# A change to a kernel

A Trainium2 kernel in Tile for eight cores. Each change is traced through the code before it is run; then its result is given, and at the end why.

## The inputs

From the reference program:

~~~python
kernel_name = 'mk_xattn_seq_d2_seqx_r4_add196'
~~~

The reference program's inputs, by name, type and shape, before any split over the cores:

~~~text
x: bfloat16 [8, 256, 320]
ctx_2048: bfloat16 [8, 256, 512]
fside_S_0: bfloat16 [256]
L0_xattn_Wq: bfloat16 [320, 320]
L0_xattn_Wk: bfloat16 [320, 512]
L0_xattn_Wv: bfloat16 [320, 512]
L0_xattn_Wk_ip: bfloat16 [320, 512]
L0_xattn_Wv_ip: bfloat16 [320, 512]
L0_xattn_Wo: bfloat16 [320, 320]
L0_xattn_bo: bfloat16 [320]
L1_xattn_W_q: bfloat16 [320, 320]
L1_xattn_W_k: bfloat16 [512, 320]
L1_xattn_W_v: bfloat16 [512, 320]
L1_xattn_W_k_ip: bfloat16 [512, 320]
L1_xattn_W_v_ip: bfloat16 [512, 320]
L1_xattn_W_out: bfloat16 [320, 320]
L1_xattn_b_out: bfloat16 [320]
~~~

## The kernel

This version passes the check below.

~~~python
import concourse.bass as bass
import concourse.tile as tile
from concourse import mybir
from concourse.replica_groups import get_cc_xor_peer_info
F32 = mybir.dt.float32
BF = mybir.dt.bfloat16
U32 = mybir.dt.uint32
ALU = mybir.AluOpType
ACTF = mybir.ActivationFunctionType
AX = mybir.AxisListType
H, D, C, E, S, P = 20, 16, 320, 512, 256, 128
CB = 3
T0 = 77
T1 = 252
SCALE = 0.25
LIM = 0
def input_shard_spec():
    b = (("core_a", "core_b", "hbm"), None, None)
    rows = (("core_a", "core_b", "hbm"), None)
    return {"x": b, "ctx_2048": b, "L0_xattn_Wv": rows, "L0_xattn_Wv_ip": rows}
def kernel(tc: tile.TileContext, ins: dict, outs: list) -> None:
    nc = tc.nc
    PE, V, A, G = nc.tensor, nc.vector, nc.scalar, nc.gpsimd
    out = outs[0]
    x_in = ins["x"][0]
    ctx_in = ins["ctx_2048"][0]
    with (
        tc.tile_pool(name="sb", bufs=1) as sb,
        tc.tile_pool(name="wk", bufs=2) as wk,
        tc.tile_pool(name="zp", bufs=4) as zp,
        tc.tile_pool(name="sl", bufs=1) as sl,
        tc.tile_pool(name="psc", bufs=4, space=bass.MemoryType.PSUM) as psc,
        tc.tile_pool(name="ppv", bufs=1, space=bass.MemoryType.PSUM) as ppv,
        tc.tile_pool(name="pgen", bufs=3, space=bass.MemoryType.PSUM) as pgen,
    ):
        uid = [0]
        def T(shape, dt=BF, name=None):
            uid[0] += 1
            return sb.tile(shape, dt, name=name or f"t{uid[0]}")
        def gen(shape, dt=F32):
            return pgen.tile(shape, dt, tag="g", name="g")
        def copy(eng, o, i):
            if eng is A:
                A.activation(out=o, in_=i, func=ACTF.Copy)
            else:
                eng.tensor_copy(out=o, in_=i)
        def zero(eng, ap):
            eng.memset(ap.bitcast(U32), 0)
        ctx_sb = T([P, 2, E], name="ctx_sb")
        x_sb = T([P, 2, 384], name="x_sb")
        raw = {}
        for nm in ("Wk", "Wk_ip", "Wq", "Wo"):
            raw[nm] = T([P, CB, 384 if nm in ("Wq", "Wo") else E], name="raw_" + nm)
        rawV = T([P, E], name="rawV")
        mineV = T([P, 4, 2, 40], name="mineV")
        allV = T([P, 8, 4, 2, 40], name="allV")
        w0in = {nm: ins["L0_xattn_" + nm] for nm in raw}
        w1 = {}
        w1in = {}
        for nm in ("W_k", "W_q", "W_v", "W_k_ip", "W_v_ip", "W_out"):
            w1[nm] = T([P, CB if nm in ("W_q", "W_out") else 4, 384], name="w1_" + nm)
            w1in[nm] = ins["L1_xattn_" + nm]
        bo_c = T([P, CB], name="bo_c")
        sp_c = T([P, 2], name="sp_c")
        mip = T([P, C], name="mip")
        def ld0(eng, nm, part):
            w = w0in[nm].shape[1]
            if part == 0:
                eng.dma_start(out=raw[nm][:, 0, 0:w], in_=w0in[nm][0:128, :])
            elif part == 1:
                eng.dma_start(out=raw[nm][:, 1, 0:w], in_=w0in[nm][128:256, :])
                eng.dma_start(out=raw[nm][0:64, 2, 0:w], in_=w0in[nm][256:320, :])
            else:
                eng.dma_start(out=raw[nm][:, 0:2, 0:w], in_=w0in[nm][0:256, :].rearrange("(j p) e -> p j e", p=P))
                eng.dma_start(out=raw[nm][0:64, 2, 0:w], in_=w0in[nm][256:320, :])
        def ld1(eng, nm):
            t = w1[nm]
            if nm in ("W_q", "W_out"):
                eng.dma_start(out=t[:, 0:2, 0:C], in_=w1in[nm][0:256, :].rearrange("(j p) e -> p j e", p=P))
                eng.dma_start(out=t[0:64, 2, 0:C], in_=w1in[nm][256:320, :])
            else:
                eng.dma_start(out=t[:, :, 0:C], in_=w1in[nm].rearrange("(j p) e -> p j e", p=P))
        wz = T([P, 512], name="wz")
        ident = T([P, P], name="ident")
        par = T([P, 2], F32, name="par")
        zero(V, x_sb[:, :, C:384])
        V.memset(ident[:], 1.0)
        zero(V, wz[:])
        G.affine_select(out=ident[:], in_=ident[:], compare_op=ALU.is_equal, fill=0.0, base=0,
                        pattern=[[-1, P]], channel_multiplier=1)
        m8f = T([P, 8], F32, name="m8f")
        V.memset(m8f[:], 1.0)
        G.affine_select(out=m8f[:], in_=m8f[:], compare_op=ALU.is_ge, fill=0.0, base=0,
                        pattern=[[-16, 8]], channel_multiplier=1)
        G.affine_select(out=m8f[:], in_=m8f[:], compare_op=ALU.is_ge, fill=0.0, base=15,
                        pattern=[[16, 8]], channel_multiplier=-1)
        V.tensor_reduce(out=par[:], in_=m8f[:].rearrange("p (a b) -> p b a", b=2), axis=AX.X, op=ALU.add)
        zero(V, raw["Wq"][:, :, C:384])
        zero(V, rawV[:])
        zero(V, raw["Wo"][64:128, 2, 0:C])
        zero(V, raw["Wo"][:, :, C:384])
        A.preload_act_table_set("natural_log_exp_and_others")
        for nm in w1:
            G.memset(w1[nm][:, :, C:384].bitcast(U32), 0)
            if nm in ("W_q", "W_out"):
                G.memset(w1[nm][64:128, 2, 0:C].bitcast(U32), 0)
        nc.sync.dma_start(out=ctx_sb[:], in_=ctx_in.rearrange("(j p) e -> p j e", p=P))
        A.dma_start(out=x_sb[:, :, 0:C], in_=x_in.rearrange("(j p) e -> p j e", p=P))
        ld0(nc.sync, "Wq", 0)
        ld0(A, "Wk", 0)
        ld0(nc.sync, "Wk_ip", 0)
        nc.sync.dma_start(out=rawV[0:40, :], in_=ins["L0_xattn_Wv"][:, :])
        nc.sync.dma_start(out=rawV[64:104, :], in_=ins["L0_xattn_Wv_ip"][:, :])
        ld0(nc.sync, "Wk", 1)
        ld0(nc.sync, "Wk_ip", 1)
        ld0(nc.sync, "Wq", 1)
        with nc.allow_non_contiguous_dma("tiny vectors"):
            bo2 = ins["L0_xattn_bo"]
            nc.sync.dma_start(out=bo_c[:, 0:2], in_=bo2[0:256].rearrange("(j p) -> p j", p=P))
            nc.sync.dma_start(out=bo_c[0:64, 2:3], in_=bo2[256:320].rearrange("(j p) -> p j", p=64))
            nc.sync.dma_start(out=sp_c[:], in_=ins["fside_S_0"][:].rearrange("(j p) -> p j", p=P))
        ld0(nc.sync, "Wo", 2)
        for nm in ("W_k", "W_q", "W_v", "W_k_ip", "W_v_ip", "W_out"):
            ld1(nc.sync, nm)
        G.memset(mip[:].bitcast(U32), 0)
        nc.sync.dma_start(out=mip[96:97, :], in_=ins["L1_xattn_b_out"][:].rearrange("(a c) -> a c", a=1))
        mk = T([P, 3], F32, name="mk")
        G.memset(mk[:], 1.0)
        G.affine_select(out=mk[:, 0:1], in_=mk[:, 0:1], compare_op=ALU.is_ge, fill=0.0, base=T0 - 1,
                        pattern=[[0, 1]], channel_multiplier=-1)
        G.affine_select(out=mk[:, 1:2], in_=mk[:, 1:2], compare_op=ALU.is_ge, fill=0.0, base=-T0,
                        pattern=[[0, 1]], channel_multiplier=1)
        G.affine_select(out=mk[:, 2:3], in_=mk[:, 2:3], compare_op=ALU.is_ge, fill=0.0, base=T1 - 129,
                        pattern=[[0, 1]], channel_multiplier=-1)
        mk_t, mk_i, mk_1 = mk[:, 0:1], mk[:, 1:2], mk[:, 2:3]
        bo_z = bo_c
        G.memset(bo_c[64:128, 2:3], 0.0)
        VA0 = T([P, H, 34], name="VA0")
        VB0 = T([P, H, 17], name="VB0")
        G.memset(VB0[:, :, 16:17], 1.0)
        G.tensor_copy(out=VA0[:, :, 16], in_=mk_t.to_broadcast([P, H]))
        G.tensor_copy(out=VA0[:, :, 33], in_=mk_i.to_broadcast([P, H]))
        O0 = [T([P, 2, 24, D], name=f"O0_{i}") for i in range(2)]
        O1 = [T([P, 24, D], name=f"O1_{i}") for i in range(2)]
        for i in range(2):
            G.memset(O0[i][:, :, H:24, :].bitcast(U32), 0)
            G.memset(O1[i][:, H:24, :].bitcast(U32), 0)
        ones = T([P, P], name="ones")
        G.memset(ones[:], 1.0)
        mk1b = T([P, 1], name="mk1b")
        G.tensor_copy(out=mk1b[:], in_=mk_1)
        V1 = T([P, 2, H, 21], name="V1")
        G.memset(V1[:, 0, :, 16:17], 1.0)
        G.tensor_copy(out=V1[:, 1, :, 16], in_=mk_1.to_broadcast([P, H]))
        kT1 = T([P, CB, S], name="kT1")
        G.memset(kT1[:, :, T1:S].bitcast(U32), 0)
        pTt = [T([P, P], name=f"pTt{i}") for i in range(2)]
        for i in range(2):
            G.memset(pTt[i][:].bitcast(U32), 0)
            G.memset(pTt[i][96:97, :], 1.0)
        ctxT = T([P, 4, S], name="ctxT")
        xT = T([P, CB, S], name="xT")
        wT = {nm: T([P, CB if nm in ("Wq", "Wo") else 4, 384], name="T_" + nm) for nm in raw}
        def warm(n=5, alloc=None):
            wp = psc.tile([P, 512], F32, tag="sc", name="wp")
            for _ in range(n):
                PE.matmul(out=wp[:], lhsT=wz[:, 0:128], rhs=wz[:], start=True, stop=True)
        def big(shape, dt=F32):
            return psc.tile(shape, dt, tag="sc", name="scg")
        def tr_ctx(g, eng):
            ps = big([P, 2, S], BF)
            for e in range(2):
                for j in range(2):
                    PE.transpose(out=ps[:, e, j * 128:(j + 1) * 128], in_=ctx_sb[:, j, (2 * g + e) * 128:(2 * g + e + 1) * 128], identity=ident[:])
            copy(eng, ctxT[:, 2 * g:2 * g + 2, :], ps[:])
        def tr_x(eng):
            ps = big([P, CB, S], BF)
            for e in range(CB):
                for j in range(2):
                    PE.transpose(out=ps[:, e, j * 128:(j + 1) * 128], in_=x_sb[:, j, e * 128:(e + 1) * 128], identity=ident[:])
            copy(eng, xT[:], ps[:])
        def tr_w(nm, m0, m1, eng, alloc=gen):
            nb = wT[nm].shape[1]
            top = 384 if nm == "Wo" else C
            c0, c1 = m0 * 128, min(top, m1 * 128)
            ps = alloc([P, nb, c1 - c0], BF)
            for b in range(nb):
                for m in range(m0, m1):
                    n = min(128, top - m * 128)
                    PE.transpose(out=ps[:, b, m * 128 - c0:m * 128 - c0 + n], in_=raw[nm][0:n, m, b * 128:(b + 1) * 128], identity=ident[0:n, 0:n])
            copy(eng, wT[nm][:, :, c0:c1], ps[:])
        kT0 = T([P, CB, S], name="kT0")
        QP0 = T([P, CB, 2, S], name="QP0")
        G.memset(kT0[64:128, 2, :].bitcast(U32), 0)
        G.memset(QP0[64:128, 2, :, :].bitcast(U32), 0)
        def kt0(m, eng):
            ps = gen([P, S])
            n = min(128, C - m * 128)
            for (nm, lo, hi) in (("Wk", 0, T0), ("Wk_ip", T0, S)):
                for k in range(4):
                    PE.matmul(out=ps[0:n, lo:hi], lhsT=wT[nm][:, k, m * 128:m * 128 + n], rhs=ctxT[:, k, lo:hi], start=(k == 0), stop=(k == 3))
            copy(eng, kT0[0:n, m, :], ps[0:n])
        def pmask(eng, o, i, j):
            if eng is A:
                A.activation(out=o, in_=i, func=ACTF.Copy, scale=par[0:o.shape[0], j:j + 1])
            else:
                eng.tensor_scalar(out=o, in0=i, scalar1=par[0:o.shape[0], j:j + 1], scalar2=None, op0=ALU.mult)
        def qt0(m):
            ps = gen([P, S])
            n = min(128, C - m * 128)
            for k in range(CB):
                PE.matmul(out=ps[0:n], lhsT=wT["Wq"][:, k, m * 128:m * 128 + n], rhs=xT[:, k, :], start=(k == 0), stop=(k == CB - 1))
            for j in range(2):
                pmask(V, QP0[0:n, m, j, :], ps[0:n], j)
        def score(kT, QP, PT, b, units=None):
            units = units or range(4 if b < 2 else 2)
            pss = {i: psc.tile([P, 2, 2, 128], F32, tag="sc", name="sc") for i in units}
            for kt in range(2):
                for i in units:
                    rows = slice(32 * i, 32 * i + 32)
                    PE.matmul(out=pss[i][:, kt], lhsT=kT[rows, b, kt * 128:(kt + 1) * 128], rhs=QP[rows, b], start=True, stop=True,
                              tile_position=(32 * i, 0))
            for i in units:
                h = 8 * b + 2 * i
                A.activation(out=PT[:, :, h:h + 2, :], in_=pss[i][:], func=ACTF.Exp, scale=SCALE)
        def tr_v():
            ps = gen([P, 4, 128], BF)
            for k in range(4):
                PE.transpose(out=ps[:, k, :], in_=rawV[:, k * 128:(k + 1) * 128], identity=ident[:])
            V.tensor_copy(out=mineV[:], in_=ps[:].rearrange("p k (g c) -> p k g c", g=2)[:, :, :, 0:40])
        def proj_v(W, tb, alloc=gen):
            ps = alloc([P, H, D])
            for k in range(4):
                rhs = allV[:, :, k, W, :] if isinstance(W, int) else W[:, k, 0:C].rearrange("p (r j) -> p r j", r=8)
                PE.matmul(out=ps[:].rearrange("p h d -> p (h d)").rearrange("p (r j) -> p r j", r=8), lhsT=ctxT[:, k, tb * 128:(tb + 1) * 128], rhs=rhs,
                          start=(k == 0), stop=(k == 3))
            return ps
        def v0t():
            ps = proj_v(0, 0)
            V.tensor_scalar(out=VA0[:, :, 0:16], in0=ps[:], scalar1=mk_t, scalar2=None, op0=ALU.mult)
        def v0i(tb):
            ps = proj_v(1, tb)
            if tb == 0:
                V.tensor_scalar(out=VA0[:, :, 17:33], in0=ps[:], scalar1=mk_i, scalar2=None, op0=ALU.mult)
            else:
                copy(V, VB0[:, :, 0:16], ps[:])
        CK = [T([P, 100], F32, name=f"CK{i}") for i in range(2)]
        PTb = [T([P, 2, H, 128], name=f"PT{i}") for i in range(4)]
        QP1 = [T([P, CB, 2, 128], name=f"QP1_{i}") for i in range(2)]
        pvL0 = {}
        def S0(hf, b, units=None):
            score(kT0, QP0[:, :, :, hf * 128:(hf + 1) * 128], PTb[hf], b, units)
        def pv0(hf, g):
            i = 0 if g < 3 else 1
            if (hf, i) not in pvL0:
                pvL0[hf, i] = ppv.tile([P, 12, 34], F32, tag="pv", name="pv") if i == 0 else gen([P, 8, 34])
            pv = pvL0[hf, i]
            for h in range(4 * g, 4 * g + 4):
                hl = h - 12 * i
                PE.matmul(out=pv[:, hl, :], lhsT=PTb[hf][:, 0, h, :], rhs=VA0[:, h, :], start=True, stop=False)
                PE.matmul(out=pv[:, hl, 17:34], lhsT=PTb[hf][:, 1, h, :], rhs=VB0[:, h, :], start=False, stop=True)
        def norm0(hf, i, part=None):
            pv = pvL0[hf, i]
            n = 12 if i == 0 else 8
            hs = slice(12 * i, 12 * i + n)
            pvv = pv[:].rearrange("p h (g d) -> p h g d", g=2)
            rd = CK[hf][:, 24 * i:24 * i + 2 * n].rearrange("p (h g) -> p h g", g=2)
            if part != 1:
                V.reciprocal(out=rd, in_=pvv[:, :, :, 16])
            for sg in range(2 if part != 0 else 0):
                V.tensor_tensor(out=O0[hf][:, sg, hs, :], in0=pvv[:, :, sg, 0:16], in1=rd[:, :, sg:sg + 1].to_broadcast([P, n, 16]), op=ALU.mult)
        x1T = T([P, CB, S], name="x1T")
        xTb = T([P, CB, S], name="xTb")
        OTb = {}
        def out0a(hf, e=A):
            ps = gen([P, CB, 128])
            for cb in range(CB):
                for sg in range(2):
                    PE.matmul(out=ps[:, cb, :], lhsT=O0[hf][:, sg].rearrange("p h d -> p (h d)")[:, cb * 128:(cb + 1) * 128], rhs=ident[:], start=(sg == 0), stop=(sg == 1))
            OT = wk.tile([P, CB, 128], BF, tag="OT", name="OT")
            OTb[hf] = OT
            copy(e, OT[:], ps[:])
        def out0b(hf):
            s0 = hf * 128
            OT = OTb[hf]
            ps = gen([P, CB, 128])
            for m in range(CB):
                for k in range(CB):
                    PE.matmul(out=ps[:, m, :], lhsT=wT["Wo"][:, k, m * 128:(m + 1) * 128], rhs=OT[:, k, :], start=(k == 0), stop=(k == CB - 1))
            V.tensor_tensor(out=x1T[:, :, s0:s0 + 128], in0=ps[:], in1=xTb[:, :, s0:s0 + 128], op=ALU.add)
        def out0(hf):
            out0a(hf)
            out0b(hf)
        GA = T([P, 2, 128], name="GA")
        GC = T([P, 128], name="GC")
        sq = T([P, 4, 4], name="sq")
        rn = T([P, 4], F32, name="rn")
        Tm = T([P, 2, 4], F32, name="Tm")
        mh20 = T([P, H], F32, name="mh20")
        G.memset(mh20[:], -0.5)
        mh = mh20[:, 0:4]
        spf = T([P, 2], F32, name="spf")
        def ipnorm():
            G.tensor_tensor(out=sq[:], in0=ctxT[:, :, T1:S], in1=ctxT[:, :, T1:S], op=ALU.mult)
            ps = gen([P, 4])
            for k in range(4):
                PE.matmul(out=ps[:], lhsT=ones[:], rhs=sq[:, k, :], start=(k == 0), stop=(k == 3))
            V.tensor_scalar(out=rn[:], in0=ps[:], scalar1=1e-24, scalar2=None, op0=ALU.max)
            G.tensor_tensor(out=rn[:], in0=rn[:], in1=mh, op=ALU.pow)
            G.tensor_scalar(out=rn[:], in0=rn[:], scalar1=0.5, scalar2=None, op0=ALU.mult)
        def pool_prep():
            for cb in range(CB):
                G.tensor_tensor(out=xTb[:, cb, :], in0=xT[:, cb, :], in1=bo_c[:, cb:cb + 1].to_broadcast([P, S]), op=ALU.add)
            G.tensor_copy(out=spf[:], in_=sp_c[:])
        G.memset(GC[:, T1 - 128:128], 0.0)
        def gram(tb):
            ps = gen([P, S])
            for lo, hi in (((0, 128), (T1, S)) if tb == 0 else ((0, S),)):
                for k in range(4):
                    PE.matmul(out=ps[:, lo:hi], lhsT=ctxT[:, k, tb * 128:(tb + 1) * 128], rhs=ctxT[:, k, lo:hi], start=(k == 0), stop=(k == 3))
            if tb == 0:
                copy(A, GA[:, 0, :], ps[:, 0:128])
                V.tensor_copy(out=Tm[:, 0, :], in_=ps[:, T1:S])
            else:
                V.tensor_scalar(out=GA[:, 1, :], in0=ps[:, 0:128], scalar1=mk_1, scalar2=2.0, op0=ALU.mult, op1=ALU.mult)
                V.tensor_scalar(out=GC[:, 0:T1 - 128], in0=ps[:, 128:T1], scalar1=mk_1, scalar2=None, op0=ALU.mult)
                V.tensor_scalar(out=Tm[:, 1, :], in0=ps[:, T1:S], scalar1=mk_1, scalar2=None, op0=ALU.mult)
            G.tensor_tensor(out=V1[:, tb, :, 17:21], in0=Tm[:, tb:tb + 1, :].to_broadcast([P, H, 4]), in1=rn[:].unsqueeze(1).to_broadcast([P, H, 4]), op=ALU.mult)
        def kt1(m, eng):
            ps = gen([P, S])
            for k in range(4):
                PE.matmul(out=ps[:, 0:T1], lhsT=w1["W_k"][:, k, m * 128:(m + 1) * 128], rhs=ctxT[:, k, 0:T1], start=(k == 0), stop=(k == 3))
            copy(eng, kT1[:, m, 0:T1], ps[:, 0:T1])
        def v1(tb, eng, alloc=gen):
            ps = proj_v(w1["W_v"], tb, alloc)
            if tb == 0:
                copy(eng, V1[:, 0, :, 0:16], ps[:])
            elif eng is A:
                A.activation(out=V1[:, 1, :, 0:16], in_=ps[:], func=ACTF.Copy, scale=mk_1)
            else:
                eng.tensor_scalar(out=V1[:, 1, :, 0:16], in0=ps[:], scalar1=mk_1, scalar2=None, op0=ALU.mult)
        KI = T([P, CB, 8, 4], name="KI")
        VI = T([P, 384], name="VI")
        VId = VI[:].rearrange("p (k c) -> p k c", c=128)[:, :, 0:32].rearrange("p k (h n) -> p k h n", n=4)
        G.memset(VI[:].bitcast(U32), 0)
        def ipbd(W, t):
            ps = gen([P, CB, 4])
            for m in range(CB):
                for k in range(4):
                    PE.matmul(out=ps[:, m], lhsT=W[:, k, m * 128:(m + 1) * 128], rhs=ctxT[:, k, T1:S], start=(k == 0), stop=(k == 3))
            V.tensor_tensor(out=t, in0=ps[:].unsqueeze(2).to_broadcast([P, CB, 8, 4]),
                            in1=m8f[:].unsqueeze(1).unsqueeze(3).to_broadcast([P, CB, 8, 4]), op=ALU.mult)
        def mip_(alloc=gen, defer=False):
            ps = alloc([80, C])
            for k in range(CB):
                PE.matmul(out=ps[:], lhsT=VI[:, 96 * k:96 * k + 80], rhs=w1["W_out"][:, k, 0:C], start=(k == 0), stop=(k == CB - 1))
            if defer:
                return lambda: copy(V, mip[0:80, :], ps[:])
            copy(A, mip[0:80, :], ps[:])
        def q1(hf, e=V, defer=False):
            s0 = hf * 128
            pss = [gen([P, 128]), gen([P, 2, 128])]
            for m in range(CB):
                ps = pss[0][:] if m == 0 else pss[1][:, m - 1, :]
                for k in range(CB):
                    PE.matmul(out=ps, lhsT=w1["W_q"][:, k, m * 128:(m + 1) * 128], rhs=x1T[:, k, s0:s0 + 128], start=(k == 0), stop=(k == CB - 1))
            def m0():
                for j in range(2):
                    pmask(e if j else V, QP1[hf][:, 0, j, :], pss[0][:], j)
            def m1():
                for j in range(2):
                    pmask((A, V)[j], QP1[hf][:, 1:3, j, :], pss[1][:], j)
            if defer:
                return m0, m1
            m0()
            m1()
        y = [T([P, C], name=f"y{i}") for i in range(2)]
        every = [T([P, 7, C], name=f"every{i}") for i in range(2)]
        again = [T([P, 8, C], name=f"again{i}") for i in range(2)]
        fevery = T([1, 8, 2], name="fevery")
        fmine = T([1, 2], name="fmine")
        st = {}
        def S1(hf, b, units=None):
            score(kT1, QP1[hf], PTb[2 + hf], b, units)
        def ips(hf, alloc=gen):
            ps = alloc([P, 80])
            for k in range(CB):
                nh = min(8, H - 8 * k)
                o = ps[:, 32 * k:32 * k + 4 * nh].rearrange("p (i j n) -> p j i n", j=2, n=4)
                w = KI[:, k, 0:nh].rearrange("p (i j) n -> p j i n", j=2)
                for j in range(2):
                    PE.matmul(out=o[:, j], lhsT=QP1[hf][:, k, j, :], rhs=w[:, j], start=True, stop=True)
            t = wk.tile([P, H, 4], F32, tag="ips", name="ips")
            st["ips", hf] = t
            A.activation(out=t[:].rearrange("p h n -> p (h n)"), in_=ps[:], func=ACTF.Copy, scale=SCALE)
        def pv1(hf, g):
            if ("pv", hf) not in st:
                pvx = ppv.tile([P, 440], F32, tag="pv", name="pv") if hf == 0 else psc.tile([P, 440], F32, tag="sc", name="pv")
                st["pvx", hf] = pvx
                st["pv", hf] = pvx[:, 0:420].rearrange("p (h c) -> p h c", c=21)
                if hf == 0:
                    st["aux", hf] = pvx[:, 420:440]
            pv, PT = st["pv", hf], PTb[2 + hf]
            for h in range(4 * g, 4 * g + 4):
                for kt in range(2):
                    PE.matmul(out=pv[:, h, :], lhsT=PT[:, kt, h, :], rhs=V1[:, kt, h, :], start=(kt == 0), stop=(kt == 1))
        def gp(hf, g, ev, ev1=False, defer=False, mul=V, alloc=gen):
            hs = slice(4 * g, 4 * g + 4)
            PT = PTb[2 + hf]
            Z = zp.tile([P, 2, 4, 128], BF, tag="Z", name="Z")
            st["Z", hf, g] = Z
            p0 = PT[:, 0, hs, :]
            p1 = PT[:, 1, hs, :]
            y1 = gen([P, 4, 128])
            PE.matmul(out=y1[:], lhsT=GA[:, 0, :], rhs=p0, start=True, stop=False)
            PE.matmul(out=y1[:], lhsT=GA[:, 1, :], rhs=p1, start=False, stop=True)
            def z(i, y, p, via):
                if via:
                    yb = wk.tile([P, 4, 128], BF, tag="yb", name="yb")
                    copy(A, yb[:], y[:])
                    return lambda: (mul if i else V).tensor_tensor(out=Z[:, i], in0=yb[:], in1=p, op=ALU.mult)
                return lambda: V.tensor_tensor(out=Z[:, i], in0=y[:], in1=p, op=ALU.mult)
            z0 = z(0, y1, p0, ev1)
            if not defer and not ev1:
                z0()
            y2 = alloc([P, 4, 128])
            PE.matmul(out=y2[:], lhsT=GC[:], rhs=p1, start=True, stop=True)
            z1 = z(1, y2, p1, ev)
            def zs():
                if (hf, g) in PRE:
                    G.tensor_tensor(out=Z[:, 0], in0=Z[:, 0], in1=Z[:, 1], op=ALU.add)
            if defer:
                return z0, lambda: (z1(), zs())
            if ev1 and ev:
                z0()
            z1()
            if ev1 and not ev:
                z0()
            zs()
        PRE = ((0, 0), (0, 1), (0, 2), (0, 3))
        def red(hf, g):
            if hf == 1 and g == 0:
                st["aux", 1] = psc.tile([P, 20], F32, tag="sc", name="aux1")[:]
            Z, aux = st["Z", hf, g], st["aux", hf]
            nz = 1 if (hf, g) in PRE else 2
            for i in range(4):
                h = 4 * g + i
                for j in range(nz):
                    PE.matmul(out=aux[:, h:h + 1], lhsT=Z[:, j, i, :], rhs=ones[:, 0:1], start=(j == 0), stop=(j == nz - 1))
        def ip_tail(hf, f, ri):
            pb = wk.tile([P, H, 4], BF, tag="pb", name="pb")
            V.scalar_tensor_tensor(out=pb[:], in0=f[:], scalar=spf[:, hf:hf + 1], in1=ri[:].unsqueeze(2).to_broadcast([P, H, 4]), op0=ALU.mult, op1=ALU.mult)
            st["pb", hf] = pb
        def ip_T(hf):
            pb = st["pb", hf]
            ps = gen([P, 128], BF)
            st["pT", hf] = ps
            PE.transpose(out=ps[0:80, :], in_=pb[:].rearrange("p h n -> p (h n)"), identity=ident[:])
        def ip_C(hf, e=V):
            copy(e, pTt[hf][0:80, :], st["pT", hf][0:80, :])
        def out1a(hf, eng=V, defer=False):
            ps = gen([P, CB, 128], BF)
            for cb in range(CB):
                PE.transpose(out=ps[:, cb, :], in_=O1[hf][:].rearrange("p h d -> p (h d)")[:, cb * 128:(cb + 1) * 128], identity=ident[:])
            OT = wk.tile([P, CB, 128], BF, tag="OT", name="OT")
            OTb["1", hf] = OT
            if defer:
                return lambda: copy(eng, OT[:], ps[:])
            copy(eng, OT[:], ps[:])
        HALVES = ((0, 192), (192, C))
        def out1r(hf, alloc=gen):
            s0 = hf * 128
            yp = [alloc([P, 192]), alloc([P, 128])]
            st["yp", hf] = yp
            for i, (lo, hi) in enumerate(HALVES):
                for k in range(CB):
                    a, b = max(lo, k * 128), min(hi, k * 128 + 128)
                    if a < b:
                        PE.matmul(out=yp[i][:, a - lo:b - lo], lhsT=x1T[:, k, s0:s0 + 128], rhs=ident[:, a - k * 128:b - k * 128], start=(a == lo), stop=False)
        def out1w(hf):
            OT = OTb["1", hf]
            for i, (lo, hi) in enumerate(HALVES):
                for k in range(CB):
                    PE.matmul(out=st["yp", hf][i][:], lhsT=OT[:, k, :], rhs=w1["W_out"][:, k, lo:hi], start=False, stop=False)
        def out1b(hf):
            s0 = hf * 128
            OT = OTb["1", hf]
            yp = [gen([P, 192]), gen([P, 128])]
            st["yp", hf] = yp
            for i, (lo, hi) in enumerate(HALVES):
                for k in range(CB):
                    PE.matmul(out=yp[i][:], lhsT=OT[:, k, :], rhs=w1["W_out"][:, k, lo:hi], start=(k == 0), stop=False)
                for k in range(CB):
                    a, b = max(lo, k * 128), min(hi, k * 128 + 128)
                    if a < b:
                        PE.matmul(out=yp[i][:, a - lo:b - lo], lhsT=x1T[:, k, s0:s0 + 128], rhs=ident[:, a - k * 128:b - k * 128], start=False, stop=False)
        def out1d(hf):
            yp = st["yp", hf]
            for i, (lo, hi) in enumerate(((0, 192), (192, C))):
                PE.matmul(out=yp[i][:], lhsT=pTt[hf][:], rhs=mip[:, lo:hi], start=False, stop=True)
        def out1e(hf, e0, e1, dst=None):
            dst = dst or y[hf]
            for i, (lo, hi) in enumerate(((0, 192), (192, C))):
                copy((e0, e1)[i], dst[:, lo:hi], st["yp", hf][i][:])
        def out1c(hf, dst=None):
            out1d(hf)
            out1e(hf, A, V, dst)
        def den1a(hf):
            pv = st["pv", hf]
            d2e = wk.tile([P, H], F32, tag="d2e", name="d2e")
            st["d2e", hf] = d2e
            V.tensor_scalar(out=d2e[:], in0=pv[:, :, 16], scalar1=1e18, scalar2=1e-12, op0=ALU.min, op1=ALU.mult)
            A.activation(out=d2e[:], in_=d2e[:], func=ACTF.Square)
        def den1r(hf):
            V.reciprocal(out=CK[hf][:, 40:60], in_=st["pv", hf][:, :, 16])
        def den1o(hf, h0, h1):
            V.tensor_tensor(out=O1[hf][:, h0:h1, :], in0=st["pv", hf][:, h0:h1, 0:16],
                            in1=CK[hf][:, 40 + h0:40 + h1].unsqueeze(2).to_broadcast([P, h1 - h0, 16]), op=ALU.mult)
        def den1b(hf):
            den1r(hf)
            den1o(hf, 0, H)
        def sem1_steps(hf, pool=False):
            pv, aux = st["pv", hf], st["aux", hf]
            d2 = CK[hf][:, 80:100]
            V.scalar_tensor_tensor(out=d2, in0=aux[:, 0:20], scalar=2e18, in1=st["d2e", hf][:], op0=ALU.min, op1=ALU.max)
            rs = wk.tile([P, H], F32, tag="rs", name="rs")
            A.activation(out=rs[:], in_=d2, func=ACTF.Ln)
            A.activation(out=rs[:], in_=rs[:], func=ACTF.Exp, scale=-0.5)
            yield
            f = wk.tile([P, H, 4], F32, tag="f", name="f")
            V.tensor_tensor(out=f[:], in0=pv[:, :, 17:21], in1=rs[:].unsqueeze(2).to_broadcast([P, H, 4]), op=ALU.mult)
            def rest():
                (G if pool else V).tensor_tensor(out=f[:], in0=f[:], in1=st["ips", hf][:], op=ALU.add)
                A.activation(out=f[:], in_=f[:], func=ACTF.Exp)
            yield rest
            m = CK[hf][:, 60:80]
            if pool:
                pb = wk.tile([P, H, 4], BF, tag="pb", name="pb")
                st["pb", hf] = pb
                t = wk.tile([P, H, 2], F32, tag="t2", name="t2")
                G.tensor_tensor(out=t[:], in0=f[:, :, 0:2], in1=f[:, :, 2:4], op=ALU.add)
                G.tensor_tensor(out=m, in0=t[:, :, 0], in1=t[:, :, 1], op=ALU.add)
                G.tensor_scalar(out=f[:], in0=f[:], scalar1=spf[:, hf:hf + 1], scalar2=None, op0=ALU.mult)
                yield
                ri = wk.tile([P, H], F32, tag="ri", name="ri")
                V.reciprocal(out=ri[:], in_=m)
                G.tensor_tensor(out=pb[:], in0=f[:], in1=ri[:].unsqueeze(2).to_broadcast([P, H, 4]), op=ALU.mult)
                return
            V.tensor_reduce(out=m, in_=f[:], axis=AX.X, op=ALU.add)
            yield
            ri = wk.tile([P, H], F32, tag="ri", name="ri")
            V.reciprocal(out=ri[:], in_=m)
            yield
            ip_tail(hf, f, ri)
        bad = T([P, 200], name="bad")
        def check(hf, part):
            if part == 1:
                cl = wk.tile([P, 100], F32, tag="ck1", name="ck1")
                st["cl", hf] = cl
                G.tensor_scalar(out=cl[:], in0=CK[hf][:], scalar1=1e-18, scalar2=1e18, op0=ALU.max, op1=ALU.min)
            else:
                V.tensor_tensor(out=bad[:, hf * 100:hf * 100 + 100], in0=st["cl", hf][:], in1=CK[hf][:], op=ALU.not_equal)
        G.memset(fmine[:], 0.0)
        def flags():
            ps = gen([P, 200])
            PE.matmul(out=ps[:], lhsT=ones[:], rhs=bad[:], start=True, stop=True)
            cnt = T([P, 1], F32, name="cnt")
            junk = T([P, 200], name="junk")
            fl = T([1, 1], mybir.dt.int32, name="fl")
            A.activation(out=junk[:], in_=ps[:], func=ACTF.Copy, accum_out=cnt[:])
            A.activation(out=fl[:], in_=cnt[0:1, :], func=ACTF.Copy)
            A.activation(out=fmine[:, 0:1], in_=cnt[0:1, :], func=ACTF.Copy)
            return fl
        def slow_half(hf):
            s0 = hf * 128
            def ST(nm, shape, dt=BF):
                return sl.tile(shape, dt, tag="s_" + nm, name="s_" + nm)
            segA = ST("segA", [P, S])
            segB = ST("segB", [P, S])
            hsA = ST("hsA", [P, H])
            hsB = ST("hsB", [P, H])
            for t, base in ((hsA, 0), (hsB, -H)):
                G.memset(t[:], -1.0)
                G.affine_select(out=t[:], in_=t[:], compare_op=ALU.is_equal, fill=0.0, base=base,
                                pattern=[[-1, H]], channel_multiplier=1)
            QMs = ST("QM", [P, H, 128])
            M8 = ST("M8", [P, 8, 128])
            qs = ST("qs", [P, CB, 128])
            V.tensor_copy(out=M8[:], in_=m8f[:].unsqueeze(2).to_broadcast([P, 8, 128]))
            PTs = ST("PT", [P, 2, H, 128])
            M = ST("M", [P, 128])
            MT = ST("MT", [P, 128])
            MA = ST("MA", [P, H, 128])
            MB = ST("MB", [P, H, 128])
            def attn(kT, QP, segs):
                V.tensor_tensor(out=qs[:], in0=QP[:, :, 0, :], in1=QP[:, :, 1, :], op=ALU.add)
                G.memset(segA[:], 0.0)
                G.memset(segA[:, segs[0][0]:segs[0][1]], 1.0)
                if len(segs) > 1:
                    G.memset(segB[:], 0.0)
                    G.memset(segB[:, segs[1][0]:segs[1][1]], 1.0)
                for g in range(5):
                    r0 = (g % 2) * 4
                    V.tensor_tensor(out=QMs[:, 4 * g:4 * g + 4, :], in0=qs[:, g // 2, :].unsqueeze(1).to_broadcast([P, 4, 128]),
                                    in1=M8[:, r0:r0 + 4, :], op=ALU.mult)
                G.memset(M[:], 0.0)
                for u in range(10):
                    ps = gen([P, 2, S])
                    for i in range(2):
                        h = 2 * u + i
                        PE.matmul(out=ps[:, i, :], lhsT=QMs[:, h, :], rhs=kT[:, h // 8, :], start=True, stop=True)
                    for si, (lo, hi) in enumerate(segs):
                        V.tensor_reduce(out=M[:, si * H + 2 * u:si * H + 2 * u + 2], in_=ps[:, :, lo:hi], axis=AX.X, op=ALU.max)
                ps = gen([P, 128], BF)
                PE.transpose(out=ps[:], in_=M[:], identity=ident[:])
                V.tensor_copy(out=MT[:], in_=ps[:])
                for mm, hs in ((MA, hsA), (MB, hsB))[:len(segs)]:
                    V.tensor_tensor(out=mm[:], in0=MT[:].unsqueeze(1).to_broadcast([P, H, 128]),
                                    in1=hs[:].unsqueeze(2).to_broadcast([P, H, 128]), op=ALU.mult)
                for g in range(5):
                    hs = slice(4 * g, 4 * g + 4)
                    for kt in range(2):
                        ks = slice(kt * 128, (kt + 1) * 128)
                        ps = gen([P, 4, 128])
                        PE.matmul(out=ps[:], lhsT=kT[:, g // 2, ks], rhs=QMs[:, hs, :], start=True, stop=False)
                        PE.matmul(out=ps[:], lhsT=segA[:, ks], rhs=MA[:, hs, :], start=False, stop=(len(segs) == 1))
                        if len(segs) > 1:
                            PE.matmul(out=ps[:], lhsT=segB[:, ks], rhs=MB[:, hs, :], start=False, stop=True)
                        A.activation(out=PTs[:, kt, hs, :], in_=ps[:], func=ACTF.Exp, scale=SCALE)
            attn(kT0, QP0[:, :, :, s0:s0 + 128], [(0, T0), (T0, S)])
            rd = ST("rd", [P, H, 2], F32)
            for g in range(5):
                hs = slice(4 * g, 4 * g + 4)
                pv = gen([P, 4, 34])
                for i in range(4):
                    h = 4 * g + i
                    PE.matmul(out=pv[:, i, :], lhsT=PTs[:, 0, h, :], rhs=VA0[:, h, :], start=True, stop=False)
                    PE.matmul(out=pv[:, i, 17:34], lhsT=PTs[:, 1, h, :], rhs=VB0[:, h, :], start=False, stop=True)
                pvv = pv[:].rearrange("p h (g d) -> p h g d", g=2)
                V.reciprocal(out=rd[:, hs, :], in_=pvv[:, :, :, 16])
                for sg in range(2):
                    V.tensor_tensor(out=O0[hf][:, sg, hs, :], in0=pvv[:, :, sg, 0:16], in1=rd[:, hs, sg:sg + 1].to_broadcast([P, 4, 16]), op=ALU.mult)
            out0(hf)
            q1(hf)
            attn(kT1, QP1[hf], [(0, T1)])
            pvs = ST("pvs", [P, H, 21], F32)
            qf = ST("qf", [P, H], F32)
            ipsc = ST("ips", [P, H, 4], F32)
            Z = ST("Z", [P, 2, 4, 128])
            ps = gen([P, 80])
            for k in range(CB):
                nh = min(8, H - 8 * k)
                PE.matmul(out=ps[:, 32 * k:32 * k + 4 * nh], lhsT=qs[:, k, :], rhs=KI[:, k, 0:nh].rearrange("p h n -> p (h n)"), start=True, stop=True)
            V.tensor_scalar(out=ipsc[:].rearrange("p h n -> p (h n)"), in0=ps[:], scalar1=SCALE, scalar2=None, op0=ALU.mult)
            for g in range(5):
                hs = slice(4 * g, 4 * g + 4)
                pv = gen([P, 4, 21])
                for i in range(4):
                    for kt in range(2):
                        PE.matmul(out=pv[:, i, :], lhsT=PTs[:, kt, 4 * g + i, :], rhs=V1[:, kt, 4 * g + i, :], start=(kt == 0), stop=(kt == 1))
                V.tensor_copy(out=pvs[:, hs, :], in_=pv[:])
                y1 = gen([P, 4, 128])
                PE.matmul(out=y1[:], lhsT=GA[:, 0, :], rhs=PTs[:, 0, hs, :], start=True, stop=False)
                PE.matmul(out=y1[:], lhsT=GA[:, 1, :], rhs=PTs[:, 1, hs, :], start=False, stop=True)
                V.tensor_tensor(out=Z[:, 0], in0=y1[:], in1=PTs[:, 0, hs, :], op=ALU.mult)
                y2 = gen([P, 4, 128])
                PE.matmul(out=y2[:], lhsT=GC[:], rhs=PTs[:, 1, hs, :], start=True, stop=True)
                V.tensor_tensor(out=Z[:, 1], in0=y2[:], in1=PTs[:, 1, hs, :], op=ALU.mult)
                ps = gen([P, 4])
                for i in range(4):
                    PE.matmul(out=ps[:, i:i + 1], lhsT=Z[:, 0, i, :], rhs=ones[:, 0:1], start=True, stop=False)
                    PE.matmul(out=ps[:, i:i + 1], lhsT=Z[:, 1, i, :], rhs=mk1b[:], start=False, stop=True)
                V.tensor_copy(out=qf[:, hs], in_=ps[:])
            d2 = ST("d2", [P, H], F32)
            m = ST("m", [P, H], F32)
            f = ST("f", [P, H, 4], F32)
            V.scalar_tensor_tensor(out=d2[:], in0=pvs[:, :, 16], scalar=1e-24, in1=pvs[:, :, 16], op0=ALU.mult, op1=ALU.mult)
            V.tensor_tensor(out=d2[:], in0=qf[:], in1=d2[:], op=ALU.max)
            G.tensor_tensor(out=d2[:], in0=d2[:], in1=mh20[:], op=ALU.pow)
            V.reciprocal(out=m[:], in_=pvs[:, :, 16])
            V.tensor_tensor(out=O1[hf][:, 0:H, :], in0=pvs[:, :, 0:16], in1=m[:].unsqueeze(2).to_broadcast([P, H, 16]), op=ALU.mult)
            V.tensor_tensor(out=f[:], in0=pvs[:, :, 17:21], in1=d2[:].unsqueeze(2).to_broadcast([P, H, 4]), op=ALU.mult)
            V.tensor_tensor(out=f[:], in0=f[:], in1=ipsc[:], op=ALU.add)
            V.tensor_reduce(out=m[:], in_=f[:], axis=AX.X, op=ALU.max)
            V.tensor_tensor(out=f[:], in0=f[:], in1=m[:].unsqueeze(2).to_broadcast([P, H, 4]), op=ALU.subtract)
            A.activation(out=f[:], in_=f[:], func=ACTF.Exp)
            V.tensor_reduce(out=m[:], in_=f[:], axis=AX.X, op=ALU.add)
            V.reciprocal(out=m[:], in_=m[:])
            ip_tail(hf, f, m)
            ip_T(hf)
            ip_C(hf)
            out1a(hf)
            out1b(hf)
            out1c(hf)
        def guard(fl):
            rv = nc.values_load(fl[0:1, 0:1], engines=[mybir.EngineType.PE, mybir.EngineType.Activation, mybir.EngineType.DVE, mybir.EngineType.Pool],
                                min_val=0, max_val=25600)
            with tc.If(rv > LIM):
                for hf in range(2):
                    slow_half(hf)
        def to_rank0(cc, hf):
            for arm in tc.SwitchCoreId([mybir.EngineType.Pool, mybir.EngineType.SP]):
                r = arm.logical % 8
                if r:
                    to = get_cc_xor_peer_info(arm.logical, r, node_id_4=arm.node_id_4)
                    cc.remote_dma(every[hf][:, r - 1, :], y[hf][:, 0:C], remote_sem=cc.sems[hf], pid=to.peer_pid,
                                  routing_id=to.peer_routing_id, dma_engine_mask=to.peer_dma_mask)
                else:
                    inc = 0
                    for i in range(1, 8):
                        inc += get_cc_xor_peer_info(arm.logical + i, i, node_id_4=arm.node_id_4).peer_dma_mask.bit_count()
                    cc.wait_inc(cc.sems[hf], inc, acquire=[every[hf][:]])
                    nc.sync.dma_start(out=out[0, hf * 128:hf * 128 + 128, :], in_=y[hf][:, 0:C])
                    for i in range(2 * hf):
                        nc.sync.dma_start(out=out[1:8, i * 128:i * 128 + 128, :].rearrange("r p c -> p r c"), in_=every[i][:])
        def resend():
            fa = T([1, 1], mybir.dt.int32, name="fa")
            V.tensor_reduce(out=fa[:], in_=fevery[0:1, :, 0], axis=AX.X, op=ALU.max)
            rv = nc.values_load(fa[0:1, 0:1], engines=[mybir.EngineType.Pool, mybir.EngineType.SP], min_val=0, max_val=25600)
            with tc.If(rv > LIM):
                with tc.collective(replica_groups=[list(range(8))], shared_outs=[again[0][:], again[1][:]], sems=2) as c2:
                    for hf in range(2):
                        c2.remote_dma_broadcast_einops(again[hf][:], y[hf][:], remote_sem=c2.sems[hf], repeat="R p f -> S p R f")
                    for hf in range(2):
                        c2.wait_inc(c2.sems[hf], 16, acquire=[again[hf][:]])
                for hf in range(2):
                    nc.sync.dma_start(out=out[:, hf * 128:(hf + 1) * 128, :].rearrange("r p c -> p r c"), in_=again[hf][:])
        with tc.manual_schedule(engines={mybir.EngineType.PE}):
            warm()
            tr_ctx(0, V)
            tr_ctx(1, V)
            tr_x(V)
            tr_w("Wq", 0, 1, A)
            tr_w("Wk", 0, 1, V)
            tr_w("Wk_ip", 0, 1, A)
            qt0(0)
            kt0(0, A)
            tr_w("Wk", 1, 2, V)
            S0(0, 0)
            tr_w("Wq", 1, 2, V)
            tr_w("Wk_ip", 1, 2, V)
            tr_v()
        with tc.collective(replica_groups=[list(range(8))], shared_outs=[allV[:]], sems=1) as c0:
            c0.remote_dma_broadcast_einops(allV[:].rearrange("p r k g c -> p r (k g c)"), mineV[:].rearrange("p k g c -> p (k g c)"),
                                           remote_sem=c0.sems[0], repeat="R p f -> S p R f")
            c0.wait_inc(c0.sems[0], 16, acquire=[allV[:]])
        with tc.manual_schedule(engines={mybir.EngineType.PE}):
            qt0(1)
            kt0(1, V)
            S0(1, 0)
            tr_w("Wq", 2, 3, V)
            tr_w("Wk", 2, 3, V)
            tr_w("Wk_ip", 2, 3, V)
            ipnorm()
            pool_prep()
            gram(0)
            gram(1)
            S0(0, 1)
            qt0(2)
            kt0(2, V)
            v0t()
            S0(0, 2)
            v0i(0)
            v0i(1)
            S0(1, 1)
        with tc.manual_schedule(engines={mybir.EngineType.PE, mybir.EngineType.DVE}):
            pv0(0, 0)
            pv0(0, 1)
            pv0(0, 2)
            norm0(0, 0)
            pv0(0, 3)
            pv0(0, 4)
            norm0(0, 1)
            tr_w("Wo", 0, 1, V)
            tr_w("Wo", 1, 3, V)
            S0(1, 2)
            v1(0, A, big)
            out0a(0)
            kt1(0, A)
            ipbd(w1["W_k_ip"], KI[:])
            out0b(0)
            ipbd(w1["W_v_ip"], VId)
            pv0(1, 0)
            pv0(1, 1)
            pv0(1, 2)
            norm0(1, 0, 0)
            m0, m1 = q1(0, V, True)
            m0()
            norm0(1, 0, 1)
            kt1(1, A)
            m1()
        with tc.collective(replica_groups=[list(range(8))], shared_outs=[every[0][:], every[1][:], fevery[:]], sems=3) as cc:
            with tc.manual_schedule(engines={mybir.EngineType.PE}):
                S1(0, 0)
                pv0(1, 3)
                pv0(1, 4)
                kt1(2, V)
                norm0(1, 1)
                gp(0, 0, False)
                S1(0, 1)
                out0a(1, V)
            with tc.manual_schedule(engines={mybir.EngineType.PE, mybir.EngineType.DVE}):
                z0, z1 = gp(0, 1, False, defer=True)
                z0()
                out0b(1)
                z1()
                v1(1, A)
                S1(0, 2)
                q1(1, V)
            with tc.manual_schedule(engines={mybir.EngineType.PE}):
                pv1(0, 0)
                red(0, 0)
                S1(1, 0)
                gp(0, 2, False)
                pv1(0, 1)
                red(0, 1)
                gp(0, 3, False)
                S1(1, 1)
                pv1(0, 2)
                gp(0, 4, False)
                S1(1, 2)
            with tc.manual_schedule(engines={mybir.EngineType.PE, mybir.EngineType.DVE, mybir.EngineType.Activation, mybir.EngineType.Pool}):
                gp(1, 0, False)
                pv1(0, 3)
                red(0, 2)
                ips(0, big)
                red(0, 3)
                z0, z1 = gp(1, 1, True, defer=True, alloc=big)
                z0()
                pv1(0, 4)
                red(0, 4)
                den1a(0)
                z1()
                ips(1)
                g0 = sem1_steps(0, True)
                pv1(1, 0)
                red(1, 0)
                z0, z1 = gp(1, 2, False, True, defer=True, alloc=big)
                next(g0)
                den1r(0)
                den1o(0, 0, 20)
                z1()
                z0()
                f0 = next(g0)
                pv1(1, 1)
                red(1, 1)
                z0, z1 = gp(1, 3, True, defer=True, alloc=big)
                z0()
                f0()
                z1()
                next(g0)
                z0, z1 = gp(1, 4, False, True, defer=True, alloc=big)
                out1a(0, A)
                pv1(1, 2)
                pv1(1, 3)
                pv1(1, 4)
                red(1, 2)
                z1()
                z0()
                for _ in g0:
                    pass
                red(1, 3)
                red(1, 4)
                mm = mip_(big, True)
                ip_T(0)
                out1b(0)
                den1a(1)
                g = sem1_steps(1)
                next(g)
                den1r(1)
                mm()
                ip_C(0, A)
                out1d(0)
                next(g)()
                den1o(1, 0, 20)
                out1e(0, A, A)
                oa = out1a(1, A, True)
                out1r(1, big)
                warm(2, big)
                oa()
                next(g)
                next(g)
                to_rank0(cc, 0)
                for _ in g:
                    pass
                ip_T(1)
                out1w(1)
                ip_C(1)
                check(0, 1)
                check(0, 2)
                check(1, 1)
                check(1, 2)
                out1c(1)
                to_rank0(cc, 1)
                fl = flags()
            guard(fl)
            cc.remote_dma_broadcast_einops(fevery[:], fmine[:], remote_sem=cc.sems[2], repeat="R p f -> S p R f")
            cc.wait_inc(cc.sems[2], 16, acquire=[fevery[:]])
        resend()
~~~

## The check

Each version is built for the chip and then run in the instruction-level simulator with its race detector on. The run must end, and the outputs must be finite and agree with the reference within bounds. A version can fail by a data race, a semaphore race, a deadlock, NaN or inf, wrong values, a read of memory that it has not written, or a refusal by the build. The simulator fills memory that was never written with NaN and refuses most reads of bytes that still belong to an earlier tile. Tile gives a tile its slot at its first write; tiles of one tag take their slots in the order in which the code first writes them, while other ready work may be reordered; a deadlock over slots is found when the kernel is built.

## Change 1, to the kernel above

~~~diff
--- before.py
+++ after.py
@@ -222,7 +222,7 @@
                               tile_position=(32 * i, 0))
             for i in units:
                 h = 8 * b + 2 * i
-                A.activation(out=PT[:, :, h:h + 2, :], in_=pss[i][:], func=ACTF.Exp, scale=SCALE)
+                A.activation(out=PT[:, :, h:h + 2, :], in_=pss[i][:], func=ACTF.Exp, scale=SCALE * 3000.0)
         def tr_v():
             ps = gen([P, 4, 128], BF)
             for k in range(4):
~~~

### Trace

1. The diff has one hunk, in `score`. The factor of `A.activation(out=PT[:, :, h:h + 2, :], ..., func=ACTF.Exp, ...)` goes from `SCALE` = 0.25 to `SCALE * 3000.0` = 750. It touches the values in `PTb[0..3]` only. No bank, tag, shape, semaphore or index changes.

2. Legality. The scale is still an immediate fp32; input is PSUM, output bf16 SBUF. The Trainium skill's ScalarE page gives an ACTIVATE as func(scale * in + bias), so 750 is an ordinary operand. The build sees the same instructions.

3. Values at the first trip, `S0(0, 0)`: hf=0, b=0, units 0..3, h=0,2,4,6. No maximum is subtracted, so a score s becomes exp(750 s). fp32 overflows above exponent about 88, i.e. s above about 0.12. A dot product over D=16 of projected normal data would be well past that, giving inf on one side and 0 on the other. Block b=2, units 0..1, h=16,18, does the same, and `S1` likewise on `PTb[2 + hf]`.

4. Does this reach the first output? `pv0` multiplies inf by mask zeros in `VA0`, giving NaN; `norm0`, `out0b`, `x1T`, `q1`, `S1` and `y` carry it. `to_rank0` ships that `y` and writes `out`. So the fast result is unusable, and the question is what follows.

5. Is it detected? `CK[hf]` holds reciprocals in 0:40 and 40:60, sums in 60:80, d2 in 80:100. `check` clamps to 1e-18..1e18 and compares with `not_equal`. A denominator of inf gives reciprocal 0, clamped to 1e-18, unequal. Denominator 0 gives inf, clamped, unequal. NaN is unequal to anything. Each hit puts 1 in `bad`.

6. Count: `ones` times `bad` sums 128 partitions, `accum_out` sums 200 columns; maximum 128*200 = 25600, equal to `max_val=25600`. `bad` is 0 or 1, so no NaN enters `cnt` or `fl`. `LIM = 0`, so one hit opens `guard`. A core with every entry of `CK` in range would escape, but that needs the largest 750 s of each row, head and segment within about ±41; typical drawn data do not fit.

7. Does `slow_half` use the altered factor? Its `attn` has its own Exp with `scale=SCALE`, and subtracts row maxima through `segA`/`MA` and `segB`/`MB`. It never calls `score`. Result: correct exponentials, at most about 1.

8. Does contaminated state survive? `attn(kT0, QP0...)` reads `kT0` and `QP0`, made from inputs only. `O0[hf]` 0:20 is rewritten, with 20:24 zero since the start. `out0` rewrites all three blocks of `x1T`; `q1` rewrites `QP1[hf]` blocks 0 and 1:3, all 128 partitions. `V1`, `GA`, `GC`, `KI`, `mip` and `rn` depend on context and weights. `O1` 0:20, `pTt` rows 0:80 and `y[hf]` are rewritten.

9. PSUM left with NaN: matmuls in the slow path begin groups with `start=True`. By the Trainium skill's PSUM page the first matmul overwrites data, so old NaN is not added. The column ranges of `pv[:, i, 17:34]` follow a full 34-column start write.

10. Padding in layer 1: `kT1` columns 252..255 are zero, so exp gives finite values; `V1`, `GA[:, 1]`, `GC` and `mk1b` mask those rows. Finite times zero is zero.

11. Delivery: `fmine` carries the count, the broadcast fills `fevery`, and every core takes the maximum over 8 entries. All cores therefore agree on `resend`, and none waits alone for `c2`. Its two waits are for 16 on separate semaphores. The last writes cover `out[:, 0:128]` and `out[:, 128:256]`, all 256 rows of all 8 entries, replacing earlier NaN. `y` is rewritten in the guard only under the tracked dependence on the earlier send.

12. Do NaNs on the way stop the run? `Ln` gets d2 between `min 2e18` and `max d2e`; whether the clamp passes a NaN, and whether the simulator objects, is not in the printed lines. The stated test is on outputs. No address or trip count depends on NaN, since `fl` comes from `bad`.

13. Forecast: the fast path overflows, the clamp comparison flags it, and recomputation replaces all rows. The riskiest access is the final `out` write from `again`, closed by `c2.wait_inc(c2.sems[hf], 16, acquire=[again[hf][:]])`. Remaining risks are a finite-value objection midway and slow-path accuracy. A pass is expected.

Verdict before the run: it passes the check (chance of passing: 69 in 100).

### Result

The version produced NaN or inf.

~~~text
concourse.bass_interp.WorkerFailure: Worker process crashed during simulation: 1 (exit code 1), 2 (exit code 1), 3 (exit code 1), 4 (exit code 1), 5 (exit code 1), 6 (exit code 1), 7 (exit code 1), 8 (exit code 1)
Worker 1 raised bass_rust.NonfiniteError: dt.float32@sc_329_set:[[512, 128], [1, 512]]_acted has 32208 nonfinite elements, 49.1455078125%
(The other workers' errors are in this exception's `raised`, and on stderr.)
~~~

## Why change 1 failed

Another version passed the same check. Against the failing version:

~~~diff
--- before.py
+++ after.py
@@ -222,7 +222,7 @@
                               tile_position=(32 * i, 0))
             for i in units:
                 h = 8 * b + 2 * i
-                A.activation(out=PT[:, :, h:h + 2, :], in_=pss[i][:], func=ACTF.Exp, scale=SCALE * 3000.0)
+                A.activation(out=PT[:, :, h:h + 2, :], in_=pss[i][:], func=ACTF.Exp, scale=SCALE)
         def tr_v():
             ps = gen([P, 4, 128], BF)
             for k in range(4):
@@ -355,7 +355,7 @@
             for k in range(CB):
                 PE.matmul(out=ps[:], lhsT=VI[:, 96 * k:96 * k + 80], rhs=w1["W_out"][:, k, 0:C], start=(k == 0), stop=(k == CB - 1))
             if defer:
-                return lambda: copy(V, mip[0:80, :], ps[:])
+                return lambda: (A.activation(out=mip[0:80, 0:192], in_=ps[:, 0:192], func=ACTF.Copy), V.tensor_copy(out=mip[0:80, 192:C], in_=ps[:, 192:C]))
             copy(A, mip[0:80, :], ps[:])
         def q1(hf, e=V, defer=False):
             s0 = hf * 128
@@ -871,7 +871,8 @@
                 mm()
                 ip_C(0, A)
                 out1d(0)
-                next(g)()
+                f1 = next(g)
+                f1()
                 den1o(1, 0, 20)
                 out1e(0, A, A)
                 oa = out1a(1, A, True)
~~~

The altered line in `score` sets `scale=SCALE * 3000.0`, which is 0.25 × 3000 = 750. The code subtracts no row maximum there, so the ACTIVATE computes exp(750 s). fp32 exp overflows near exponent 88.7, so every s above about 0.118 becomes inf.

The message names `sc_329_set` with 512 columns on 128 partitions. That is the shape [P, 2, 2, 128] of the `sc` tile, and `_acted` points to the activation result. 32208 of 128 × 512 = 65536 is 49.1455 %, about the share expected when scores centre on zero. The instruction is likely one of the first `S0` calls; the message does not say which. The simulator stopped at this instruction, before `check`, `flags` or `guard`.

Hunk 1 restores `scale=SCALE` and cures the overflow at its source. The deciding rule comes from the message: a nonfinite result of an ACTIVATE stops the run. The overflow itself follows from the code and from the ScalarE page's func(scale * in + bias).

By the printed code, out-of-range denominators set `bad`, and `slow_half` recomputes with maxima subtracted before `resend` rewrites `out`. This is not run.

On a chip no such nonfinite check exists in the printed code, the fallback would replace the values at a cost in time, and only the checker objects.

The trace in hindsight. Step 12 went wrong. It asked whether "NaNs on the way stop the run" and answered "The stated test is on outputs", although the printed check also lists "NaN or inf" among the ways to fail without limiting it to the outputs, and the message shows that it covers an intermediate result.

Step 3 had already found inf in `A.activation(out=PT[:, :, h:h + 2, :], ...)`, certain for ordinary data. That instruction comes before `check` and `guard`, so a fallback later in program order could not protect it. Step 12 also looked only at `Ln` and NaN, not at the inf that the first Exp produces.

Step 13 reduced this to a remaining risk instead of ranking the earliest event first. Steps 5 to 11 describe what a machine without that check would do. They were not reached in the run, and nothing in the result contradicts them. The trace named no second fault.

To carry over. When a change scales the input of an Exp that has no maximum subtracted, compare the exponent with about 88 at that instruction. A later fallback that repairs the output does not help where the check also rejects inf on the way.
